# A change to a kernel

A Trainium2 kernel in Tile. Each change is traced through the code before it is run; then its result is given, and at the end why.

## The inputs

From the reference program:

~~~python
kernel_name = 'mk_decoder_postln_d2_seqx_r4_229e72'
~~~

The reference program's inputs, by name, type and shape:

~~~text
x: float32 [4, 512, 256]
ctx_1024: float32 [4, 1601, 256]
fside_1xSxS2_0: float32 [1, 512, 1601]
mask_BxS2_if1: int32 [4, 1601]
L0_attn_theta_K: float32 [256, 256]
L0_attn_theta_V: float32 [256, 256]
L0_attn_theta_Q: float32 [256, 256]
L0_attn_W0: float32 [256, 256]
L0_attn_b0: float32 [256]
L0_xattn_W1: float32 [256, 256]
L0_xattn_b1: float32 [256]
L0_xattn_W2: float32 [256, 256]
L0_xattn_b2: float32 [256]
L0_ffn_Wr: float32 [256, 8]
L0_ffn_br: float32 [8]
L0_ffn_Wi: float32 [8, 256, 1024]
L0_ffn_bi: float32 [8, 1024]
L0_ffn_Wg: float32 [8, 256, 1024]
L0_ffn_bg: float32 [8, 1024]
L0_ffn_Wo: float32 [8, 1024, 256]
L0_ffn_bo: float32 [8, 256]
L0_ffn_gamma: float32 [8, 256]
L0_ffn_beta: float32 [8, 256]
L1_attn_w_qkv: float32 [768, 256]
L1_attn_w_out: float32 [256, 256]
L1_xattn_Wq: float32 [256, 256]
L1_xattn_bq: float32 [256]
L1_xattn_Wk: float32 [256, 256]
L1_xattn_bk: float32 [256]
L1_xattn_Wv: float32 [256, 256]
L1_xattn_bv: float32 [256]
L1_xattn_Wo: float32 [256, 256]
L1_xattn_bo: float32 [256]
L1_ffn_ln_gamma: float32 [256]
L1_ffn_ln_beta: float32 [256]
L1_ffn_fc1_q: int32 [256, 1024]
L1_ffn_fc1_scales: float32 [2, 1024]
L1_ffn_fc1_bias: float32 [1024]
L1_ffn_fc2_q: int32 [1024, 256]
L1_ffn_fc2_scales: float32 [8, 256]
L1_ffn_fc2_bias: float32 [256]
~~~

## The kernel

This version passes the check below. Parts that the changes do not touch are left out, as marked.

~~~python
import math
from contextlib import ExitStack, contextmanager
import concourse.bass as bass
import concourse.tile as tile
from concourse import mybir
from concourse.masks import make_identity
from concourse._compat import with_exitstack
F32 = mybir.dt.float32
I32 = mybir.dt.int32
BF16 = mybir.dt.bfloat16
AF = mybir.ActivationFunctionType
ALU = mybir.AluOpType
AX = mybir.AxisListType
PSUM = bass.MemoryType.PSUM
P = 128
B, S, D = 4, 512, 256
S2 = 1601
NT = S // P
NKT = (S2 + P - 1) // P
KLAST = S2 - (NKT - 1) * P
E, FF = 8, 1024
NF = FF // P
NH, HD = 16, 16
# ... lines 24 to 29 left out
def kn_of(kt):
    return P if kt < NKT - 1 else KLAST
@with_exitstack
def decoder(ctx: ExitStack, tc: tile.TileContext, a: dict, out: bass.AP):
    nc = tc.nc
    persist = ctx.enter_context(tc.tile_pool(name="persist", bufs=1))
    small = ctx.enter_context(tc.tile_pool(name="small", bufs=4))
    psum = {}
    @contextmanager
    def psum_stage(n, pairs=3):
        with tc.tile_pool(name=f"psA{n}", bufs=pairs, space=PSUM) as pa:
            with tc.tile_pool(name=f"psB{n}", bufs=8 - 2 * pairs, space=PSUM) as pb:
                psum["A"], psum["B"] = pa, pb
                yield
    def wide():
        return psum["A"].tile([P, 2, 512], F32, tag="wide", name="wide")
    def bank():
        return psum["B"].tile([P, 512], F32, tag="bank", name="bank")
# ... lines 48 to 59 left out
    def weight(pool, name):
        src = a[name]
        t = pool.tile([P, 2, src.shape[1]], F32, tag=name, name=name)
        nc.sync.dma_start(t, src.rearrange("(c p) n -> p c n", p=P))
        return t
    def row(pool, name):
        n = a[name].shape[0]
# ... lines 67 to 69 left out
    def column(pool, name):
        src = a[name]
        t = pool.tile([P, src.shape[1]], F32, tag=name, name=name)
# ... lines 73 to 102 left out
    def rstd_newton(mv, n=NT):
        half = small.tile([P, NT], F32, tag="half", name="half")[:, :n]
        nc.vector.tensor_scalar(half, mv[:, :, 1], 1e-5, -0.5, ALU.add, ALU.mult)
        bits = small.tile([P, NT], I32, tag="bits", name="bits")[:, :n]
        nc.vector.tensor_scalar(bits, half.bitcast(I32), 1, None, ALU.logical_shift_right)
        rs = small.tile([P, NT], F32, tag="rstd", name="rstd")[:, :n]
        nc.vector.tensor_scalar(rs.bitcast(I32), bits, -1.0, float(0x9EF759DF), ALU.mult, ALU.add)
        for _ in range(3):
            part = small.tile([P, NT], F32, tag="part", name="part")[:, :n]
            nc.vector.tensor_tensor(part, rs, half, ALU.mult)
# ... lines 113 to 144 left out
    def transposed(src):
        ps = wide()
# ... lines 147 to 160 left out
    p2in = ph2in.enter_context(tc.tile_pool(name="p2in", bufs=1))
# ... lines 162 to 164 left out
    with (
        psum_stage(2, 2),
        tc.tile_pool(name="p1w", bufs=1) as p1w,
        tc.tile_pool(name="p1", bufs=2) as p1,
        ExitStack() as ordered,
    ):
# ... lines 171 to 179 left out
        ps = wide()
# ... lines 181 to 184 left out
        ps = bank()
        mm(ps[:, :D], [(ones, b0)])
        nc.vector.tensor_copy(b0b, ps[:, :D])
        w1 = weight(p2in, "w1")
        w2T = weight(p2in, "w2T")
        b1 = column(p2in, "b1")
        b2 = column(p2in, "b2")
        fs = p2in.tile([P, NT, S2], F32, tag="fs", name="fs")
        nc.sync.dma_start(fs, a["fside"].rearrange("o (t p) k -> p (o t) k", p=P))
        def load_ctxT(pool, b):
            t = pool.tile([P, 2, S2], F32, tag="ctxT", name="ctxT")
            nc.sync.dma_start(t, a["ctxT"][b].rearrange("(c p) k -> p c k", p=P))
            return t
        KHALF = (NKT + 1) // 2
        def load_ctx(b):
            ta = p2in.tile([P, KHALF, D], F32, tag="ctxa", name="ctxa")
            nc.sync.dma_start(ta, a["ctx"][b, : KHALF * P].rearrange("(t p) d -> p t d", p=P))
            tb = p2in.tile([P, NKT - KHALF, D], F32, tag="ctxb", name="ctxb")
            n = (NKT - 1) * P
            nc.sync.dma_start(
                tb[:, : NKT - 1 - KHALF, :],
                a["ctx"][b, KHALF * P : n].rearrange("(t p) d -> p t d", p=P),
            )
            nc.sync.dma_start(tb[:KLAST, NKT - 1 - KHALF, :], a["ctx"][b, n:])
            return [ta[:, k, :] for k in range(KHALF)] + [tb[:, k, :] for k in range(NKT - KHALF)]
        ctx_first = (load_ctxT(p2in, 0), load_ctx(0))
# ... lines 211 to 226 left out
        def ttt(b):
# ... lines 228 to 230 left out
            for n, w in (("kT", thK), ("qT", thQ)):
                ps = wide()
# ... lines 233 to 236 left out
                kq.append(t)
# ... lines 238 to 242 left out
            for i in range(NT):
                blk = slice(i * P, (i + 1) * P)
                n = slice(i * P, S)
                ps = wide()
# ... lines 247 to 256 left out
            for l in range(1, NLEV):
                pt = bank()
# ... lines 259 to 262 left out
                pa = bank()
# ... lines 264 to 270 left out
                pc = bank()
# ... lines 272 to 278 left out
            def out_of(j):
                ps = bank()
# ... lines 281 to 286 left out
            for j in range(NT):
                blk = slice(j * P, (j + 1) * P)
                ps = bank()
# ... lines 290 to 298 left out
                ps = bank()
# ... lines 300 to 304 left out
            yield
            to_xT(b)
        ordered.enter_context(tc.manual_schedule())
        going, waiting, turn = [ttt(0)], [1, 2, 3], 0
        while going:
            for g in list(going):
                if next(g, going) is going:
                    going.remove(g)
            turn += 1
            if waiting and len(going) < 2 and turn >= 7:
                going.append(ttt(waiting.pop(0)))
            if turn == 9:
                clear_rows()
    stage.enter_context(psum_stage(0))
    moe_w = ExitStack()
    pmw = moe_w.enter_context(tc.tile_pool(name="pmw", bufs=2, side="right"))
    prt = moe_w.enter_context(tc.tile_pool(name="prt", bufs=1, side="right"))
    rsm = moe_w.enter_context(tc.tile_pool(name="rsm", bufs=2, side="right"))
# ... lines 323 to 329 stand in the diff
                nc.gpsimd.indirect_dma_start(
                    t, None, a[name], bass.IndirectOffsetOnAxis(ap=e, axis=0)
                )
            ts.append(t)
        return ts
    def unordered(key, inst):
        tc.declare_no_dep(inst.ins, group=key, reason="rows of their own")
        tc.add_to_no_dep_group(key, inst.ins)
    wr = weight(prt, "Wr")
    br = row(prt, "br")
    cmoe = prt.tile([P, a["c_moe"].shape[1]], F32, tag="cmoe", name="cmoe")
    nc.sync.dma_start(cmoe, a["c_moe"])
    before = prt.tile([P, P], F32, tag="before", name="before")
    nc.sync.dma_start(before, a["c_before"])
    full = prt.tile([P, P], F32, tag="full", name="full")
    nc.gpsimd.memset(full, 1.0)
    fields, at_ = {}, 0
    for name, n in (("iota", E), ("base", E), ("more", NMORE), ("upto", E * E), ("dyn", NDYN), ("p", 2)):
# ... lines 348 to 357 left out
    expert_in = ("eWi", "eWg")
# ... lines 359 to 366 left out
    def first_of(p, sel):
        m = t4("tm")
        nc.vector.tensor_reduce(m, p, AX.X, ALU.max)
        at = t48("tat")
        nc.vector.tensor_tensor(at, p, bcE(m), ALU.is_equal)
        where = t48("twh")
        nc.vector.tensor_scalar(where, at, -16.0, None, ALU.mult)
# ... lines 374 to 379 left out
    def route(b):
        ps = bank()
# ... lines 382 to 419 left out
        ps = bank()
# ... lines 421 to 440 left out
        placed.append(rows)
# ... lines 442 to 444 left out
        picks.append(ws)
# ... lines 446 to 455 left out
    def blocks_left():
        ps = bank()
# ... lines 458 to 523 left out
    VW = HD + 1
    VROW = NH * VW + HD - 1
    vd = {b: tc.dram_tile((P, NKT * VROW), F32, name=f"vd{b}") for b in (2, 3)}
    with tc.tile_pool(name="p2", bufs=2) as p2, ExitStack() as ordered:
# ... lines 528 to 530 left out
        side = p2.tile([P, 2], F32, tag="side", name="side", bufs=1)
        ps = wide()
# ... lines 533 to 535 left out
        ps = bank()
# ... lines 537 to 539 left out
        ps = wide()
# ... lines 541 to 543 left out
        ps = bank()
        for c in range(2):
            mm(ps[:, c : c + 1], [(wT[:, o, c * P : (c + 1) * P], b21[:, o : o + 1]) for o in range(2)])
        nc.vector.tensor_copy(side, ps[:, :2])
        QSCALE = 1.0 / math.sqrt(D)
        parts = ((0, 1024), (1024, S2 - 1024))
# ... lines 550 to 552 left out
        def more_columns(b):
            if b < B:
                ctxTs[b] = load_ctxT(p2 if b % 2 else p2in, b)
        def queries(b):
            q = p2.tile([P, 2, S], F32, tag="q", name="q", bufs=1)
            ps = wide()
            for o in range(2):
                mm(ps[:, o, :], [(gram[:, c, o * P : (o + 1) * P], xT[b][:, c, :]) for c in range(2)])
            for o in range(2):
                nc.vector.tensor_scalar(
                    q[:, o, :], ps[:, o, :], side[:, o : o + 1], QSCALE, ALU.add, ALU.mult
                )
            qs[b] = q
        def scored(b, t):
            blk = slice(t * P, (t + 1) * P)
            sc = p2.tile([P, S2], F32, tag="sc", name="sc")
            mx = small.tile([P, 2], F32, tag="mx", name="mx")
            for h, (k0, kw) in enumerate(parts):
                ps = wide()
# ... lines 572 to 578 left out
                nc.vector.tensor_tensor_reduce(
                    out=sc[:, k0 : k0 + kw],
                    in0=flat[:, :kw],
                    in1=fs[:, t, k0 : k0 + kw],
# ... lines 583 to 593 left out
        def turned(b, t):
            sc = scs.pop((b, t))
            pT = p2.tile([P, NKT, P], F32, tag="pT", name="pT")
            for k0 in (0, 8):
                ps = wide()
                flat = ps.rearrange("p a n -> p (a n)")
                for kt in range(k0, min(k0 + 8, NKT)):
# ... lines 601 to 606 left out
                else:
                    n = NKT - 1 - k0
                    nc.vector.tensor_copy(
                        pT[:, k0 : NKT - 1, :], flat[:, : n * P].rearrange("p (k q) -> p k q", q=P)
                    )
                    nc.vector.tensor_copy(pT[:KLAST, NKT - 1, :], flat[:KLAST, n * P : (n + 1) * P])
            pTs[b, t] = pT
        def weighted(b, t):
            pT = pTs.pop((b, t))
            if t == 0:
                rs_[b] = p2.tile([P, NT, D], F32, tag="r", name="r", bufs=1)
            ps = bank()
            mm(ps[:, :D], [(pT[: kn_of(kt), kt, :], ctxns[b][kt][: kn_of(kt)]) for kt in range(NKT)])
            rs = small.tile([P, 1], F32, tag="rs", name="rs")
            nc.vector.reciprocal(rs, sums.pop((b, t)))
# ... lines 622 to 624 left out
        def closing(b):
            r = rs_.pop(b)
            mv = moments(r)
            rs = rstd_ln(mv)
            yield
            for t in range(NT):
                nc.vector.tensor_scalar(
                    x[b][:, t, :], r[:, t, :], mv[:, t, 0:1], rs[:, t : t + 1], ALU.subtract, ALU.mult
                )
            for _ in range(2):
                yield
            to_xT(b)
            for _ in range(2):
                yield
            yield from route(b)
            if b < B - 1:
                scatter(b)
        ordered.enter_context(tc.manual_schedule())
        tc.keep_in_program_order(nc.scalar.preload_act_table_set(EXP_AND_LN))
        more_columns(1)
        queries(0)
# ... lines 646 to 679 stand in the diff
        def tail():
            if tails and next(tails[0], tails) is tails:
                tails.pop(0)
        for i in range(len(steps) + 1):
            if i + 1 < len(steps):
                b, t = steps[i + 1]
                scored(b, t)
                if t == NT - 1:
                    more_columns(b + 2)
                    if b + 1 < B:
                        queries(b + 1)
# ... lines 691 to 696 stand in the diff
                weighted(b, t)
                if t == NT - 1:
                    if b + 1 < B:
# ... lines 700 to 712 stand in the diff
        assert not tails
        wrow, xrow, count = blocks_left()
        for f in values:
            f()
        ordered.close()
        scatter(B - 1, lambda inst: unordered("xs", inst))
    ph2in.close()
    late_w, late_a = ExitStack(), ExitStack()
    plw = late_a.enter_context(tc.tile_pool(name="plw", bufs=1))
    QS = 1.0 / math.sqrt(HD)
    p4a = late_a.enter_context(tc.tile_pool(name="p4a", bufs=1))
    mrow = tc.dram_tile((4 * B, S2), F32, name="mrow")
    live = p4a.tile([P, 4 * B], F32, tag="live", name="live")
    liveb = p4a.tile([P, B, 2], F32, tag="liveb", name="liveb")
    bob = p4a.tile([P, D], F32, tag="bob", name="bob")
    def const(pool, name, shape, queue):
        t = pool.tile(shape, F32, tag=name, name=name)
        queue.dma_start(t, a[name])
        return t
    qd = [tc.dram_tile((NH * 32, S), F32, name=f"qd{b}") for b in range(B)]
    ksd = [tc.dram_tile((NH * 32, S), F32, name=f"ksd{b}") for b in range(B)]
    kcd = [tc.dram_tile((NH * 32, S2), F32, name=f"kcd{b}") for b in range(B)]
    def by_head(t):
        return t.rearrange("(h r) n -> h r n", r=32)
    def behind(t, rows):
        nc.scalar.dma_start(by_head(t)[:, HD:, :], a[rows].rearrange("(h r) n -> h r n", r=HD))
    def group_tiles(pool, name, n):
# ... lines 740 to 750 stand in the diff
        for name in ("qkvQ", "qkvK", "xaQ", "xaK", "qkvV", "xaV", "outP", "xaO"):
            W[name] = weight(plw, name)
        bqc = column(plw, "bq")
        bkc = column(plw, "bk")
        bvc = column(plw, "bv")
        bo_x = row(plw, "xa_bo")
        def halves(kind, m):
            return (m,) if kind == "first" else (2 * m, 2 * m + 1)
        def weights_of(block, name, h):
            kind, m = block
            hs = halves(*block)
            if h < len(hs):
                e = m if kind == "first" else wrow[:, hs[h] : hs[h] + 1]
                loaded.setdefault((block, name), []).extend(
                    load_expert(e, (name,), p3 if name == "eWo" else pmw)
                )
        def rows_of(block):
            kind, m = block
            xb = p3.tile([P, 2, D], F32, tag="xb", name="xb", bufs=3)
            if kind == "first":
# ... lines 771 to 773 left out
            else:
                for h in range(2):
                    at = xrow[:, 2 * m + h : 2 * m + h + 1]
                    nc.gpsimd.indirect_dma_start(
                        xb[:, h, :], None, xs, bass.IndirectOffsetOnAxis(ap=at, axis=0)
                    )
            loaded[block, "x"] = xb
        def turned(block):
            xb = loaded[block, "x"]
            ps = bank()
# ... lines 784 to 791 left out
            loaded[block, "xT"] = xbT
        def first_half(block, nxt):
            xbT = loaded.pop((block, "xT"))
            g = p3.tile([P, NF, BLK], F32, tag="g", name="g")
            for name, func in (("eWi", AF.Gelu), ("eWg", AF.Sigmoid)):
                ws = loaded.pop((block, name))
                for i in range(2):
# ... lines 799 to 804 left out
                    pv = wide().rearrange("p a (h n) -> p (a h) n", n=width)
                    dst = part
                    if func == AF.Sigmoid:
                        dst = p3.tile([P, 4, BLK], F32, tag="sg", name="sg")
                        dst = dst.rearrange("p f (h n) -> p (f h) n", n=width)
                    for k, f in enumerate(fs_):
                        mm(
                            pv[:, k, :],
                            [
                                (w[:, c * FF + f * P : c * FF + (f + 1) * P], xbT[:, c, cols])
                                for c in range(2)
                            ],
                        )
                    for k, f in enumerate(fs_):
                        bias = w[:, 2 * FF + f : 2 * FF + f + 1]
                        nc.scalar.activation(dst[:, k, :], pv[:, k, :], func, bias=bias)
                    if func == AF.Sigmoid:
                        nc.vector.tensor_tensor(part, part, dst, ALU.mult)
                    if nxt and (nxt, name) not in first_loads:
                        weights_of(nxt, name, i)
            loaded[block, "g"] = g
        def second_half(block, nxt, after):
            wos, g, xb = (loaded.pop((block, n)) for n in ("eWo", "g", "x"))
            kind, m = block
            ps = bank()
            pv = ps.rearrange("p (h d) -> p h d", d=D)
            r = p3.tile([P, 2, D], F32, tag="rb", name="rb")
            for h in range(2):
                wo = wos[h % len(wos)]
                blk = slice(h * P, (h + 1) * P)
                mm(pv[:, h, :], [(g[:, f, blk], wo[:, f * D : (f + 1) * D]) for f in range(NF)])
                if len(wos) == 1 and h == 0:
                    continue
                hs = slice(0 if len(wos) == 1 else h, h + 1)
                k = hs.stop - hs.start
                nc.vector.tensor_tensor(r[:, hs], pv[:, hs], xb[:, hs], ALU.add)
                bo, gam, bet = (
                    wo[:, None, (NF + q) * D : (NF + q + 1) * D].to_broadcast([P, k, D]) for q in range(3)
                )
                nc.vector.tensor_tensor(r[:, hs], r[:, hs], bo, ALU.add)
                mv = moments(r[:, hs], k)
                rs = rstd_of(mv, eps12, k)
                for q in range(k):
                    nc.vector.tensor_scalar(
                        r[:, hs.start + q, :], r[:, hs.start + q, :], mv[:, q, 0:1], rs[:, q : q + 1],
                        ALU.subtract, ALU.mult,
                    )
                eng = nc.gpsimd if nxt else nc.vector
                eng.tensor_tensor(r[:, hs], r[:, hs], gam, ALU.mult)
                eng.tensor_tensor(r[:, hs], r[:, hs], bet, ALU.add)
                row = m * BLK if kind == "first" else E * BLK + (2 * m + h) * P
# ... lines 856 to 866 stand in the diff
            nc.scalar.dma_start(later, a["c_later"])
            ready["later"] = p4a.tile([P, 2 * P], BF16, tag="later", name="later")
            yield
            nc.gpsimd.tensor_copy(ready["later"], later)
            qt, ks = ready["qt"], ready["ks"] = [group_tiles(p4a, n, S) for n in ("qt", "ks")]
            at = qt + ks
            for i, k0 in enumerate(range(0, S2, 512)):
                kw = min(512, S2 - k0)
                for h in range(2):
                    nc.scalar.dma_start(at[2 * i + h][:, :kw], a["ctxT"][0, h * P : (h + 1) * P, k0 : k0 + kw])
            yield
            for i, k0 in enumerate(range(0, S2, 512)):
                kw = min(512, S2 - k0)
                if i < B - 1:
                    pair = [xT[1 + i][:, h, :] for h in range(2)]
                else:
                    pair = [p4a.tile([P, kw], F32, tag=f"turn{h}", name=f"turn{h}") for h in range(2)]
                for t, name in zip(pair, ("c_cos", "c_sin")):
                    nc.scalar.dma_start(t, a[name][:, k0 : k0 + kw])
                ready["turn", i] = pair
            yield
            for b in range(B):
                behind(qd[b], "c_rowq")
                behind(ksd[b], "c_rowks")
                yield
            for b in range(B):
                behind(kcd[b], "c_rowkc")
                yield
            ngs = ready["ngs"] = []
            for i in range(2 * NT):
                t = p4a.tile([P, 4, 32], F32, tag=f"ng{i}", name=f"ng{i}")
# ... lines 898 to 904 stand in the diff
                kw = min(401, S2 - k0)
                mi = p3.tile([4 * B, 401], I32, tag="mi", name="mi", bufs=1)[:, :kw]
                for b in range(B):
                    nc.sync.dma_start(
                        mi[4 * b : 4 * b + 4, :], a["mask"][b, k0 : k0 + kw].partition_broadcast(4)
                    )
                mf = p3.tile([4 * B, 401], F32, tag="mf", name="mf", bufs=1)[:, :kw]
                nc.vector.tensor_scalar(mf, mi, 0.0, MASKED, ALU.is_equal, ALU.mult)
                nc.sync.dma_start(mrow[:, k0 : k0 + kw], mf)
                nc.vector.tensor_reduce(any_[:, c : c + 1], mf, AX.X, ALU.max)
                yield
            for b in range(B):
                nc.scalar.dma_start(
                    by_head(kcd[b])[:, HD + 4, :], mrow[4 * b].partition_broadcast(NH)
                )
            yield
            left = p3.tile([4 * B, 1], F32, tag="left", name="left", bufs=1)
# ... lines 922 to 928 left out
            ps = bank()
            mm(ps[:, : 4 * B], [(ones16, dia)])
            nc.vector.tensor_copy(live, ps[:, : 4 * B])
            for b in range(B):
                nc.vector.tensor_scalar(liveb[:, b, :], bqc, live[:, 4 * b : 4 * b + 1], None, ALU.mult)
            yield
            ps = bank()
            mm(ps[0:1, :D], [(bvc[:, c : c + 1], W["xaO"][:, c, :]) for c in range(2)])
            nc.vector.tensor_tensor(bo_x, bo_x, ps[0:1, :D], ALU.add)
            yield
            ps = bank()
            mm(ps[:, :D], [(ones, bo_x)])
            nc.vector.tensor_copy(bob, ps[:, :D])
        loaded, ready = {}, {}
        for e in range(2):
            for name, t in zip(expert_in, expert_first[e]):
                loaded[("first", e), name] = [t]
        first_loads = set(loaded)
        def run(blocks, work):
# ... lines 948 to 957 stand in the diff
                if get(i + 1):
                    turned(get(i + 1))
                if i:
# ... lines 961 to 966 stand in the diff
        counts = {"f": iter(range(E)), "m": iter(range(NDYN // 2))}
        blocks = [({"f": "first", "m": "more"}[k], next(counts[k])) for k in order]
        def beside():
            ready["total"] = nc.values_load(count[0:1, 0:1], min_val=0, max_val=NDYN)
            yield from attention_first()
        more = beside()
        ordered.enter_context(tc.manual_schedule())
        run(blocks, more)
        for _ in more:
            pass
        ordered.close()
        def rest(m):
            if m < NDYN // 2:
                with tc.If(ready["total"] > 2 * m):
                    with tc.manual_schedule():
                        run([("more", m)], iter(()))
                    rest(m + 1)
        rest(11)
    moe_w.close()
    stage.close()
    with ExitStack() as s4:
        p4c = s4.enter_context(tc.tile_pool(name="p4c", bufs=1))
        p4 = s4.enter_context(tc.tile_pool(name="p4", bufs=2))
        ps2 = s4.enter_context(tc.tile_pool(name="ps2", bufs=3, space=PSUM))
        ps1 = s4.enter_context(tc.tile_pool(name="ps1", bufs=4, space=PSUM))
        psv = s4.enter_context(tc.tile_pool(name="psv", bufs=1, space=PSUM))
        s4.enter_context(tc.manual_schedule())
        LEAD = 4
        chunks = [(k, min(512, S2 - k)) for k in range(0, S2, 512)]
        NBIG = S2 // 512
        TAIL = S2 - NBIG * 512
        alone = []
        def spare():
# ... lines 1000 to 1008 stand in the diff
        def from_rows(tiles, dram, g):
            nc.sync.dma_start(tiles[g], dram[g * P : (g + 1) * P, :])
        units = [(b, g, cross) for cross in (False, True) for b in range(B) for g in range(NG)]
        index = {u: i for i, u in enumerate(units)}
        extras = [[] for _ in range(len(units) + 3)]
        quiet = [[] for _ in range(len(units) + 3)]
        starts = [[] for _ in range(len(units) + 3)]
        state = {}
        def raw_tile():
            return p4.tile([P, S + 1], F32, tag="raw", name="raw", bufs=4)[:, :S]
        def combined(b):
            ws = picks[b]
            def gather(y, t, k):
                i = (2 * b + k) * NT + t
                nc.gpsimd.indirect_dma_start(
                    y, None, ys, bass.IndirectOffsetOnAxis(ap=yrows[:, i : i + 1], axis=0)
                )
# ... lines 1026 to 1058 left out
        def self_rows(b, c):
# ... lines 1060 to 1065 left out
            def rows():
                for g in (2 * c, 2 * c + 1):
                    from_rows(kself, ksd[b], g)
                    from_rows(qt, qd[b], g)
            return [lambda: item("qkvK", ksd[b], 1.0), lambda: item("qkvQ", qd[b], QS)], rows
        def self_values(b):
            def item(k):
                ps = one()[:, :D]
                mm(ps, [(xT[b][:, c, k * P : (k + 1) * P], W["qkvV"][:, c, :]) for c in range(2)])
                dst = vself[b % 2][:, k, : NH * VW].rearrange("p (h r) -> p h r", r=VW)
                nc.scalar.copy(dst[:, :, :HD], ps.rearrange("p (h r) -> p h r", r=HD))
            return [lambda k=k: item(k) for k in range(NT)]
        def rotated(raw, n, ks, eng, tables=None):
            cos, sin = tables or (cosT[:, ks], sinT[:, ks])
            swp = p4.tile([P, S + 1], F32, tag="swp", name="swp")[:, :S]
            nc.vector.stream_shuffle(swp[:, :n], raw[:, :n], [i ^ 1 for i in range(32)])
            eng.tensor_tensor(raw[:, :n], raw[:, :n], cos[:, :n], ALU.mult)
            eng.tensor_tensor(swp[:, :n], swp[:, :n], sin[:, :n], ALU.mult)
            eng.tensor_tensor(raw[:, :n], raw[:, :n], swp[:, :n], ALU.add)
        going = []
        def flush(n):
            while len(going) > n:
                going.pop(0)()
        stream, chunk_tiles = [], []
        def chunk(n):
            while len(chunk_tiles) < min(n + 2, len(stream)):
# ... lines 1092 to 1097 left out
                chunk_tiles.append(t)
            return [chunk_tiles[n][:, h, :] for h in range(2)]
        def context(b, keys, values, here=None):
            def key(src, i, c, eng):
# ... lines 1102 to 1107 left out
                rotated(raw, kw, slice(k0, k0 + kw), eng, ready["turn", i] if here else None)
                going.append(lambda: to_rows(kcd[b], c, k0, kw, raw[:, :kw]))
            def value(src, k):
                kn, c0 = kn_of(k), (k % 4) * P
                ps = one()[:, :D]
                mm(ps[:kn], [(src()[c][:, c0 : c0 + kn], W["xaV"][:, c, :]) for c in range(2)])
                dst = vals[b % 2][:kn, k, : NH * VW].rearrange("p (h r) -> p h r", r=VW)
                nc.scalar.copy(dst[:, :, :HD], ps[:kn].rearrange("p (h r) -> p h r", r=HD))
            items = []
            for i in sorted({*keys, *values}):
                if here is None:
                    src = lambda n=len(stream): chunk(n)
                    stream.append((b, i))
                else:
                    src = lambda i=i: here[2 * i : 2 * i + 2]
                eng = nc.gpsimd if here is None else nc.vector
                if i in keys:
                    items += [lambda s=src, i=i, c=c: key(s, i, c, eng) for c in range(2)]
                if i in values:
                    items += [lambda s=src, k=k: value(s, k) for k in range(4 * i, min(4 * i + 4, NKT))]
            return items
        def cross_queries(b, c):
            def item():
# ... lines 1131 to 1137 left out
                going.append(lambda: to_rows(qd[b], c, 0, S, raw))
            def rows():
                flush(0)
                for g in (2 * c, 2 * c + 1):
                    from_rows(qt, qd[b], g)
# ... lines 1143 to 1145 left out
        def slot1(u, s):
            b, g, cross = u
            heads = (2, 3) if s % 2 == 0 else (0, 1)
# ... lines 1149 to 1152 left out
            kt = (kcross if cross else kself)[g]
            tiles = [
                (j, slice(j * 32, j * 32 + 32), ps1.tile([P, 512], F32, tag="one", name="one"))
                for j in heads
            ]
            if cross and i == 0:
                for t in range(NT):
                    for j, rows, ps in tiles:
                        mm(
                            ps[:, t * TAIL : (t + 1) * TAIL],
                            [(qt[g][rows, t * P : (t + 1) * P], kt[rows, NBIG * 512 :])],
# ... lines 1164 to 1174 left out
            for j, rows, ps in tiles:
                mm(ps, [(qt[g][rows, t * P : (t + 1) * P], kt[rows, c * 512 : (c + 1) * 512])])
            def reduce():
                for j, rows, ps in tiles:
                    if cross:
                        nc.vector.tensor_reduce(pm[:, t, j, c : c + 1], ps, AX.X, ALU.max)
                    else:
                        nc.vector.tensor_tensor_reduce(
                            out=ps,
                            in0=ps,
                            in1=diagq[:, 384 - t * P : 896 - t * P],
# ... lines 1186 to 1191 left out
                if s % 2 == 1 and c == (NBIG - 1 if cross else 0):
                    nc.vector.tensor_reduce(
                        ngs[(index[u] % 2) * NT + t][:, :, HD],
# ... lines 1195 to 1200 left out
        def subtracted(u):
            pt = one()
            for t in range(NT):
                ng = ngs[(index[u] % 2) * NT + t]
# ... lines 1205 to 1208 left out
            nc.vector.tensor_tensor(q2, qt[u[1]], pt, ALU.add)
            state["q2", u] = q2
        def scores(u, k, half, h):
            b, g, cross = u
            kn = kn_of(k) if cross else P
            kt, q2 = (kcross if cross else kself)[g], state["q2", u]
            ps = one() if u == units[-1] and half else spare()
            rows = slice((2 * half + h) * 32, (2 * half + h) * 32 + 32)
# ... lines 1217 to 1220 left out
        def exponents(u, k, half, pair):
            kn = kn_of(k) if u[2] else P
            ex = p4.tile([P, 2, S], F32, tag="ex", name="ex", bufs=4)
            if not u[2]:
                for ps in pair:
                    nc.tensor.matmul(
                        ps[:, k * P : (k + 1) * P], later_[:, :P], later_[:, P:], start=False, stop=True
# ... lines 1228 to 1230 left out
            state["ex", u, k, half] = ex
        def weighted(u, k, q0=0, q1=S):
            b, g, cross = u
            kn = kn_of(k) if cross else P
            n = NKT if cross else NT
            if k == 0 and q0 == 0:
                state["po"] = psv.tile([P, 512], F32, tag="po", name="po")
            for j in range(4):
                ex = state["ex", u, k, j // 2]
                c0 = (4 * g + j) * VW
                nc.tensor.matmul(
                    state["po"][j * 32 : j * 32 + 32, q0:q1],
                    (vals if cross else vself)[b % 2][:kn, k, c0 : c0 + 32],
# ... lines 1244 to 1249 left out
        def finish(u):
# ... lines 1251 to 1253 left out
            if g == 0:
                state["at"] = p4.tile([P, NT, D], F32, tag="at", name="at", bufs=1)
            at = state["at"]
            def divided():
# ... lines 1258 to 1262 left out
                nc.vector.reciprocal(rd, pv[:, :, :, HD])
                nc.vector.tensor_tensor(
                    at[:, :, g * 64 : (g + 1) * 64].rearrange("p t (j r) -> p t j r", r=HD),
                    pv[:, :, :, :HD],
                    rd[:, :, :, None].to_broadcast([P, NT, 4, HD]),
# ... lines 1268 to 1273 left out
            def turned(c):
# ... lines 1275 to 1277 left out
                for t in range(NT):
                    nc.tensor.transpose(
                        pt[:, t * P : (t + 1) * P], at[:, t, c * P : (c + 1) * P], ident
# ... lines 1281 to 1314 left out
        def dequantized(i):
            first, m = i < 4, i % 4
            def load():
                q = p4.tile([P, S + 1], I32, tag="raw", name="raw", bufs=4)[:, :S]
                sc = p4.tile([P, S + 1], F32, tag="swp", name="swp")[:, :S]
                if first:
# ... lines 1321 to 1332 left out
            def multiply():
                if first:
                    f1[m] = p4a.tile([P, S + 1], F32, tag=f"ks{m}", name=f"f1{m}")[:, :S]
                    dst = f1[m]
                else:
                    if m % 2 == 0:
                        t = p4a.tile([P, NT, NH * VW + HD - 1], F32, tag=f"vs{m // 2}", name=f"f2{m}")
# ... lines 1340 to 1342 left out
                q, sc = state.pop(("fc", i))
# ... lines 1344 to 1347 left out
        def bias_out():
            b2 = state["b2"] = p4a.tile([P, D], F32, tag="bob", name="b2")
# ... lines 1350 to 1373 left out
        def block(b):
            hidden = []
            def chunk_of(f):
                if not hidden:
                    if b % 2 == 0:
                        for g in range(3):
                            t = p4c.tile([P, S2 + 1], F32, tag=f"kc{g}", name=f"h{g}")
# ... lines 1381 to 1386 left out
            def first(f):
# ... lines 1388 to 1416 left out
            return [lambda f=f: first(f) for f in range(NF)], [lambda t=t: second(t) for t in range(NT)]
# ... lines 1418 to 1434 left out
        for b in range(1, B):
            i = index[b - 1, 0, False]
            summed, normal, turn = combined(b)
# ... lines 1438 to 1442 left out
            for c in range(2):
                items, rows = self_rows(b, c)
                extras[i + 1 + 2 * c] += (turn if c == 0 else []) + items
                starts[i + 2 + 2 * c].append(rows)
            extras[i + 2] += self_values(b)
        for b in range(B):
            i = index[b - 1, 0, True] if b else index[B - 1, 0, False]
            for c in range(2):
                items, rows = cross_queries(b, c)
                extras[i + (1 if b else 0) + 2 * c] += items
                starts[i + 2 + 2 * c].append(rows)
            for g in range(NG):
                starts[i + 1 + g].append(lambda b=b, g=g: from_rows(kcross, kcd[b], g))
        fetch, add, turn = combined(0)
        values1 = context(1, (), range(4))
        keys1 = context(1, range(4), ())
        chunk(0)
        vals.append(values_tile(p4c, "v1", NKT))
        for f in fetch:
            f()
        for f in first_sums:
            f()
        for f in context(0, (), range(4), here=qt + kself):
            f()
        nc.scalar.preload_act_table_set(EXP_AND_LN)
# ... lines 1468 to 1476 stand in the diff
        flush(0)
        for i, (n0, n1) in enumerate(((0, 4), (4, 6), (6, 7), (7, 8))):
            extras[i] = ([k1_, q1_, rows1] if i == 0 else []) + keys1[n0:n1] + extras[i]
        later = [context(2, range(4), ()), context(3, range(4), ())]
        for b in (2, 3):
            starts[index[b - 1, 1, True]].append(
                lambda b=b: nc.sync.dma_start(vals[b % 2].rearrange("p k r -> p (k r)"), vd[b])
            )
        for b, work in enumerate(later):
            for g in range(NG):
                n = -(-len(work) // (NG - g))
                extras[index[b, g, True]] += work[:n]
                work = work[n:]
        nothing = lambda: None
        quiet[index[1, 0, True]].append(bias_out)
        for b in range(B - 1):
            i = index[b, NG - 1, True] + 2
            steps, turn = block_input(b)
            quiet[i] += steps[:-1]
            extras[i + 1] += turn
            quiet[i + 2].append(steps[-1])
# ... lines 1498 to 1502 left out
        for i, u in enumerate(units):
            for f in starts[i]:
                f()
            nk = NKT if u[2] else NT
            work = extras[i]
            ran = 0
            alone.append(u)
            while done["n"] < ends1[u] + LEAD:
# ... lines 1511 to 1519 left out
            for k in range(nk):
                behind = (u, k - 1)
                if k == 0:
                    behind = (units[i - 1], (NKT if units[i - 1][2] else NT) - 1) if i else None
                filled = ran < len(work) and ran * nk < (k + 1) * len(work)
                if u == units[-1]:
                    pairs = [[scores(u, k, half, h) for h in range(2)] for half in range(2)]
                    for half in range(2):
                        next1()
                        exponents(u, k, half, pairs[half])
                        if quiet[i]:
                            quiet[i].pop(0)()
                    weighted(*behind)
                for half in range(2 if u != units[-1] else 0):
                    first = scores(u, k, half, 0)
                    reduce = next1()
                    exponents(u, k, half, (first, scores(u, k, half, 1)))
                    reduce()
                    if quiet[i]:
                        quiet[i].pop(0)()
                    if behind is None:
                        pass
                    elif not filled:
                        weighted(*behind, half * 256, half * 256 + 256)
                    elif half == 0:
                        weighted(*behind)
                while filled and ran < len(work) and ran * nk < (k + 1) * len(work):
                    work[ran]()
                    ran += 1
            while ran < len(work):
                work[ran]()
                ran += 1
            while quiet[i]:
                quiet[i].pop(0)()
        weighted(units[-1], NKT - 1)
        def ending():
            for work in (extras[len(units)], quiet[len(units)]):
                while work:
                    work.pop(0)()
                    yield
            steps, turn = block_input(B - 1, rstd_newton)
            for f in steps[:-1] + turn + steps[-1:]:
                f()
                yield
        firsts, seconds = zip(*(block(b) for b in range(B)))
        rest = ending()
        for work in (firsts[0], firsts[1], seconds[0], firsts[2], seconds[1], firsts[3], seconds[2], seconds[3]):
            if work is firsts[3]:
                for _ in rest:
                    pass
            for f in work:
                f()
                next(rest, None)
# ... lines 1573 to 1587 left out
def _constants():
# ... lines 1589 to 1596 left out
    lev.append(s <= t)
# ... lines 1598 to 1613 left out
    ks = np.zeros((4, 16, S), f)
    kc = np.zeros((4, 16, S2), f)
    blk = np.arange(S) // P
    for j in range(1, NT):
        q[:, j] = np.where(blk < j, f(-10000.0), f(0.0))
        ks[:, j] = blk == j
    q[:, 4] = 1.0
    ks[:, 0] = 1.0
    kc[:, 0] = 1.0
    c["c_rowq"], c["c_rowks"], c["c_rowkc"] = (np.tile(m.reshape(64, -1), (NG, 1)) for m in (q, ks, kc))
    inv = (f(1.0) / np.power(f(10000.0), np.arange(0, HD, 2, dtype=f) / f(HD))).astype(f)
    fr = (np.arange(S2, dtype=f)[:, None] * inv[None, :]).astype(f)
    em = np.concatenate([fr, fr], 1).T
    sgn = np.where(np.arange(HD) % 2 == 0, -1.0, 1.0)[:, None].astype(f)
# ... lines 1628 to 1630 left out
def _arrange(v):
    qkv = v["L1_attn_w_qkv"]
    o = {
# ... lines 1634 to 1650 left out
        "eWi": _expert_in(v["L0_ffn_Wi"], v["L0_ffn_bi"]),
        "eWg": _expert_in(v["L0_ffn_Wg"], v["L0_ffn_bg"]),
        "eWo": _expert_out(v["L0_ffn_Wo"], v["L0_ffn_bo"], v["L0_ffn_gamma"], v["L0_ffn_beta"]),
# ... lines 1654 to 1676 left out
def kernel(**inputs):
# ... lines 1678 to 1683 left out
    for name, v in arranged.items():
        v = np.ascontiguousarray(v)
        arrays[f"in_{name}"] = v
        aps[name] = nc.dram_tensor(f"in_{name}", v.shape, mybir.dt.from_np(v.dtype), kind="ExternalInput").ap()
# ... lines 1688 to 1692 left out
~~~

## The check

Each version is built for the chip and then run in the instruction-level simulator with its race detector on. The run must end, and the outputs must be finite and agree with the reference within bounds. A version can fail by a data race, a semaphore race, a deadlock, NaN or inf, wrong values, a read of memory that it has not written, or a refusal by the build. The simulator fills memory that was never written with NaN and refuses most reads of bytes that still belong to an earlier tile. Tile gives a tile its slot at its first write; tiles of one tag take their slots in the order in which the code first writes them, while other ready work may be reordered; a deadlock over slots is found when the kernel is built.

## Change 1, to the kernel above

~~~diff
--- before.py
+++ after.py
@@ -323,7 +323,9 @@
     def load_expert(e, names, pool):
         ts = []
         for name in names:
-            t = pool.tile([P, a[name].shape[1]], F32, tag=name, name=name)
+            t = pool.tile(
+                [P, a[name].shape[1]], F32, tag=name, name=name, bufs=3 if name == "eWo" else 2
+            )
             if isinstance(e, int):
                 nc.sync.dma_start(t, a[name][e * P : (e + 1) * P, :])
             else:
@@ -646,34 +648,34 @@
         scored(*steps[0])
         tails = []
         xaV = weight(p2, "xaV")
-        values, places = [], {}
-        def rows_of_values():
-            big = p2in.tile([P, NT * S2], F32, tag="fs", name="v23")
-            rest = p2in.tile([P, KHALF * D], F32, tag="ctxa", name="v2")
-            for i in range(NKT):
-                places[3, i] = big[:, i * VROW : (i + 1) * VROW]
-                j = NKT + i
-                places[2, i] = (
-                    big[:, j * VROW : (j + 1) * VROW] if i < 9 else rest[:, (i - 9) * VROW : (i - 8) * VROW]
-                )
-            for b_ in (2, 3):
-                nc.vector.memset(places[b_, NKT - 1], 0.0)
-            for t in (big[:, : 22 * VROW], rest[:, : 4 * VROW]):
-                t = t.rearrange("p (k r) -> p k r", r=VROW)
-                nc.vector.memset(t[:, :, NH * VW :], 0.0)
-                heads = t[:, :, : NH * VW].rearrange("p k (h r) -> p k h r", r=VW)
-                nc.vector.memset(heads[:, :, :, HD : HD + 1], 1.0)
+        values, places, halves = [], {}, []
+        def rows_of_values(first):
+            name, tag, n = ("v23", "fs", 22) if first else ("v2", "ctxa", 4)
+            t = p2in.tile([P, NT * S2 if first else KHALF * D], F32, tag=tag, name=name)
+            for i in range(n):
+                at = (3, i) if first and i < NKT else (2, i - NKT) if first else (2, 9 + i)
+                places[at] = t[:, i * VROW : (i + 1) * VROW]
+            nc.vector.memset(places[3 if first else 2, NKT - 1], 0.0)
+            t = t[:, : n * VROW].rearrange("p (k r) -> p k r", r=VROW)
+            nc.vector.memset(t[:, :, NH * VW :], 0.0)
+            heads = t[:, :, : NH * VW].rearrange("p k (h r) -> p k h r", r=VW)
+            nc.vector.memset(heads[:, :, :, HD : HD + 1], 1.0)
         def value(b, k):
             kn = kn_of(k)
-            ps = bank()[:, :D]
+            if not halves or len(halves) == 2:
+                halves[:] = [wide()]
+            else:
+                halves.append(halves[0])
+            ps = halves[0][:, len(halves) - 1, :D]
             mm(ps[:kn], [(ctxTs[b][:, c, k * P : k * P + kn], xaV[:, c, :]) for c in range(2)])
             dst = places[b, k][:kn, : NH * VW].rearrange("p (h r) -> p h r", r=VW)
             nc.scalar.copy(dst[:, :, :HD], ps[:kn].rearrange("p (h r) -> p h r", r=HD))
-            if b == 2 and k == NKT - 1:
+            if (b, k) == (2, 8):
                 nc.sync.dma_start(vd[2][:, : 9 * VROW], big_of(2, 0, 9))
+            if (b, k) == (3, NKT - 1):
+                nc.sync.dma_start(vd[3], big_of(3, 0, NKT))
+            if (b, k) == (2, NKT - 1):
                 nc.sync.dma_start(vd[2][:, 9 * VROW :], big_of(2, 9, NKT))
-            if b == 3 and k == NKT - 1:
-                nc.sync.dma_start(vd[3], big_of(3, 0, NKT))
         def big_of(b, k0, k1):
             first = places[b, k0]
             return bass.AP(first.tensor, first.offset, [first.ap[0], [1, (k1 - k0) * VROW]])
@@ -691,6 +693,8 @@
             tail()
             if i < len(steps):
                 turned(*steps[i])
+            else:
+                rows_of_values(True)
             tail()
             if i > 0:
                 b, t = steps[i - 1]
@@ -700,13 +704,14 @@
                         ctxns[b + 1] = load_ctx(b + 1)
                     tails.append(closing(b))
             tail()
-        values = [lambda b=b, k=k: value(b, k) for b in (2, 3) for k in range(NKT)]
-        for n in (0, 4, 0, 0, 0, 12, 0, 0, 0, 0, 0):
-            if n == 4:
+        order = [(2, k) for k in range(9)] + [(3, k) for k in range(NKT)]
+        order += [(2, k) for k in range(9, NKT)]
+        values = [lambda b=b, k=k: value(b, k) for b, k in order]
+        for n in (3, 0, 0, 0, 0, 0, 6, 0, 0, 0, 0, 0):
+            if len(values) < len(order):
                 tail()
-                rows_of_values()
-            else:
-                tail()
+            if len(values) == len(order) - 3 and len(places) == 22:
+                rows_of_values(False)
             for f in values[:n]:
                 f()
             values = values[n:]
@@ -740,11 +745,11 @@
         return [
             pool.tile([P, n + 1], F32, tag=f"{name}{g}", name=f"{name}{g}")[:, :n] for g in range(NG)
         ]
-    def values_tile(pool, name, n):
+    def values_tile(pool, name, n, eng=nc.gpsimd):
         t = pool.tile([P, n, NH * VW + HD - 1], F32, tag=name, name=name)
-        nc.gpsimd.memset(t[:, :, NH * VW :], 0.0)
+        eng.memset(t[:, :, NH * VW :], 0.0)
         heads = t[:, :, : NH * VW].rearrange("p k (h r) -> p k h r", r=VW)
-        nc.gpsimd.memset(heads[:, :, :, HD : HD + 1], 1.0)
+        eng.memset(heads[:, :, :, HD : HD + 1], 1.0)
         return t
     with tc.tile_pool(name="p3", bufs=2) as p3, ExitStack() as ordered:
         W = {}
@@ -856,11 +861,10 @@
                 nc.sync.dma_start(
                     ys[row : row + k * P, :].rearrange("(h p) d -> p h d", p=P), r[:, hs]
                 )
-                for half in range(2) if len(wos) == 1 else (h,):
-                    if nxt:
-                        weights_of(nxt, "eWo", half)
             if after:
                 rows_of(after)
+                for h in range(2):
+                    weights_of(after, "eWo", h)
         def attention_first():
             ready["diagq"] = const(p4a, "c_diagq", [P, 896], nc.scalar)
             later = p3.tile([P, 2 * P], F32, tag="c_later", name="c_later", bufs=1)
@@ -898,7 +902,6 @@
                 nc.gpsimd.memset(t, 0.0)
                 ngs.append(t)
             ready["vself"] = [values_tile(p4a, f"vs{i}", NT) for i in range(2)]
-            ready["vals"] = [values_tile(p4a, "v0", NKT)]
             yield
             any_ = p3.tile([4 * B, 4], F32, tag="any", name="any", bufs=1)
             for c, k0 in enumerate(range(0, S2, 401)):
@@ -948,10 +951,11 @@
             get = lambda i: blocks[i] if i < len(blocks) else None
             for b in blocks[:2]:
                 rows_of(b)
-            for name in ("eWi", "eWg", "eWo"):
-                for h in range(2):
-                    if (blocks[0], name) not in first_loads:
-                        weights_of(blocks[0], name, h)
+            for b in blocks[:2]:
+                for name in ("eWi", "eWg", "eWo") if b is blocks[0] else ("eWo",):
+                    for h in range(2):
+                        if (b, name) not in first_loads:
+                            weights_of(b, name, h)
             turned(blocks[0])
             for i, b in enumerate(blocks):
                 first_half(b, get(i + 1))
@@ -961,6 +965,8 @@
                     second_half(blocks[i - 1], b, get(i + 2))
                 elif get(2):
                     rows_of(get(2))
+                    for h in range(2):
+                        weights_of(get(2), "eWo", h)
                 next(work, None)
             second_half(blocks[-1], None, None)
         order = "ffmfmfmmfmfmmfmfmm" + "m" * 1
@@ -1000,9 +1006,11 @@
             return ps2.tile([P, 512], F32, tag="s2", name="s2")
         def one():
             return spare() if alone else ps1.tile([P, 512], F32, tag="one", name="one")
-        diagq, later_, qt, kself, ngs, vself, vals = (
-            ready[k] for k in ("diagq", "later", "qt", "ks", "ngs", "vself", "vals")
+        diagq, later_, qt, kself, ngs, vself = (
+            ready[k] for k in ("diagq", "later", "qt", "ks", "ngs", "vself")
         )
+        pv0 = s4.enter_context(tc.tile_pool(name="pv0", bufs=1, side="right"))
+        vals = [values_tile(pv0, "v0", NKT, nc.vector)]
         kcross = group_tiles(p4c, "kc", S2)
         def to_rows(dram, c, k0, kw, src):
             nc.sync.dma_start(by_head(dram)[8 * c : 8 * c + 8, :HD, k0 : k0 + kw], src)
@@ -1468,9 +1476,9 @@
         keys0 = context(0, range(4), (), here=qt + kself)
         (k0_, q0_), rows0 = self_rows(0, 0)
         (k1_, q1_), rows1 = self_rows(0, 1)
-        for f in keys0[0:2] + values1 + add + keys0[4:6] + turn:
+        for f in keys0[0:2] + values1[:8] + add + values1[8:] + turn + keys0[4:6]:
             f()
-        for f in (k0_, q0_, rows0, *self_values(0), *keys0[2:4], *keys0[6:8]):
+        for f in (k0_, q0_, rows0, *keys0[2:4], *keys0[6:8], *self_values(0)):
             f()
         cosT = const(p4c, "c_cos", [P, S2], nc.sync)
         sinT = const(p4c, "c_sin", [P, S2], nc.sync)
~~~

### Trace

1. Hunks in order:
- `load_expert`: tag "eWo" gets bufs=3, other names 2.
- `rows_of_values(first)`: split into the "fs" tile (22 rows of VROW) and the "ctxa" tile (4 rows). `value` now draws half of a `wide()` PSUM tile through the list `halves`. One of the three `vd` DMAs, that of `vd[2][:, : 9 * VROW]`, has a new trigger, (2, 8).
- Step loop: `rows_of_values(True)` runs where the last trip has no `turned`.
- Values loop: new `order`, new counts, new tail condition.
- `values_tile`: an `eng` argument.
- `second_half`: eWo loads for `nxt` leave the h loop; eWo for `after` is loaded after `rows_of(after)`.
- `attention_first`: tile "v0" removed.
- `run`: eWo of blocks 0 and 1 loaded up front; eWo of block 2 loaded in the `elif` branch.
- Stage 4: "v0" now in pool pv0, right side, memset on VectorE.
- Stage 4 start: `keys0`, `values1` and `self_values(0)` reordered.

2. Do the value rows keep their indices? NKT = 13 and VROW = 16*17+15 = 287. With first: i = 0..12 gives (3,0..12), and i = 13..21 gives (2,0..8). 22*287 = 6314, within NT*S2 = 6404. With not first: (2,9..12), 4*287 = 1148, within 7*256 = 1792. The zero memset takes (3,12) or (2,12), and both exist in their own call. All bytes that `big_of` reads are written: tails and ones by memset, HD columns by `value`, and row 12's upper partitions by the zero memset.

3. Are the old "fs" and "ctxa" tiles finished? The last `scored` runs at i = len(steps)-2, so `rows_of_values(True)` at i = len(steps) comes after the last read of `fs`. The last `weighted` reads ctxa at i = len(steps). The second call waits for the next loop. Closed by order.

4. Does the values loop reach its calls? `order` holds 9+13+4 = 26. Trip 1: values has 26, no tail, 3 values (2,0..2). Trip 2: 23 left, tail, 23 == 26-3 and len(places) == 22, so `rows_of_values(False)`; places becomes 26. Trips 3 to 6: tail, and 26 != 22, so no second call. Trip 7: six values, (2,3..8), and the first `vd[2]` DMA fires at (2,8). Then 17 remain after `blocks_left()`. Tails: 11 trips of 12, as many as the former 11, so `assert not tails` sees the same count.

5. Can the half-used `wide()` tile starve others? After 3 values the second wide tile has half 0 written and waits for value 4 in trip 7. The tag has 3 slots under `psum_stage(0)`. In between `closing(3)` reaches `to_xT`, whose helper `transposed` shows one `wide()` per call; `route` uses `bank()`. The body of `to_xT` is left out, but 2*512 columns is just the whole of xT[b], one tile. Two free slots cover this. The halves lie 2 KiB apart, in two banks, so a ScalarE copy of one does not meet the TensorE write of the other.

6. `halves` is also the name of a later function in the same scope. `value` is last called before the `def halves` line runs, and the function is not used before it. No clash.

7. Does SBUF grow? eWo is (8+3)*256 floats, 11264 bytes, one slot more in p3. "v0" leaves p4a: 13*287*4 = 14924 bytes. The total falls while p3 is open. In stage 4 the same 14924 bytes return on the right after `moe_w.close()`. No space question.

8. How many eWo tiles are wanted at once? `run` with order "ffmfmf...": block 0 = first 0, block 1 = first 1, block 2 = more 0. `first_loads` holds only eWi and eWg, so the initial loop loads eWo for blocks 0 and 1: `halves` gives one index each, hence tiles T0 and T1. Trip i = 0: `first_half` loads only eWi and eWg for block 1, then `turned`. With i = 0 the branch is `elif get(2)`: `rows_of(get(2))`, then `for h in range(2): weights_of(get(2), "eWo", h)`. Block 2 is "more", hs has two members, so T2 and T3 are both written. Slots: T0, T1, T2 fill three. T3 needs a fourth.

9. Who frees a slot for T3? T0 and T1 are popped only in `second_half`. T0's is `second_half(blocks[0], blocks[1], blocks[3])` at i = 1, after T3's load in program order. T3's load is `nc.gpsimd.indirect_dma_start`, since `e` is `wrow[...]` and not an int. Could it simply wait on its queue until T0 is done? T0 is read there by the matmuls, by the VectorE add of `bo`, and by `eng.tensor_tensor(r[:, hs], r[:, hs], gam, ALU.mult)` and the `bet` add, where `eng = nc.gpsimd if nxt else nc.vector`. `nxt` is block 1, so `eng` is GpSimd. T0's last readers therefore stand behind T3's load on the same engine.

10. Can that order change? The run is inside `ordered.enter_context(tc.manual_schedule())`, whose name and use fix the written order; its body is not shown. The Trainium skill, on its TensorE page, states that GpSimd's queue is strict first in, first out, so a later multiply cannot pass a load held by its wait. GpSimd waits for T0's release, and the release waits for GpSimd. T1 is released later still, and T2 belongs to block 2. No other slot comes free. The cycle is over slots, which the build finds.

11. Did the former order avoid this? It loaded eWo for `nxt` inside `second_half`, after the reads by `gam` and `bet` of the half just finished, so each new tile followed its slot's last reader. The three-slot version would also meet later pairs: at i = 6 blocks 5, 6 and 7 want 1+2+2 tiles.

12. Stage 4 order: is `qt`/`kself` data overwritten early? `rows0` writes qt[0..1] and kself[0..1]; `keys0[0:2]` reads qt[0..1], `keys0[4:6]` reads kself[0..1], and both stand in the first loop. `keys0[2:4]` and `keys0[6:8]` read qt[2..3] and kself[2..3], which `rows0` leaves alone. `values1[:8]` then `values1[8:]` keeps chunk order. `vals` is built before `vals.append` and before the first `value`, and VectorE memset to SBUF is legal.

13. Weighing: the value rows, PSUM halves, space and stage 4 order close. The eWo demand of four tiles on three slots, with the release behind the waiting load on GpSimd, is met in the first trip of `run` and does not depend on data. The remaining doubt is whether `manual_schedule` lets the GpSimd multiplies move ahead. The forecast is a deadlock, reported at build.

Verdict before the run: it deadlocks (chance of passing: 9 in 100).

### Result

The version deadlocked.

~~~text
DeadlockException: Deadlock detected!
Tile eWo_3058 (needed by I-3061, InstDMACopy from kernel.py::332) is waiting for a slot of tag 'eWo' (without tag= or offset=, a tile's tag is its name) of pool 'p3' (bufs=3); all of that tag's slots are held by eWo_2972, eWo_2974, eWo_3054.
If the tiles on a line above must be live at the same time, raise bufs= for their tag or give some of them another tag.
  line 1697, in kernel: with tile.TileContext(nc) as tc:
~~~

## Trying a fix

Steps 8 to 10 found this: eWo_2972, eWo_2974 and eWo_3054 are T0, T1 and T2 on the three slots, and waiting eWo_3058 is T3. This repair refills a slot only after its last reader, at the `after` loads too, which run three blocks ahead.

~~~diff
--- before.py
+++ after.py
@@ -770,4 +770,9 @@
                     load_expert(e, (name,), p3 if name == "eWo" else pmw)
                 )
+        out_left = []
+        def load_out(n):
+            for b, h in out_left[:n]:
+                weights_of(b, "eWo", h)
+            del out_left[:n]
         def rows_of(block):
             kind, m = block
@@ -862,8 +867,7 @@
                     ys[row : row + k * P, :].rearrange("(h p) d -> p h d", p=P), r[:, hs]
                 )
+                load_out(1)
             if after:
                 rows_of(after)
-                for h in range(2):
-                    weights_of(after, "eWo", h)
         def attention_first():
             ready["diagq"] = const(p4a, "c_diagq", [P, 896], nc.scalar)
@@ -952,9 +956,10 @@
             for b in blocks[:2]:
                 rows_of(b)
-            for b in blocks[:2]:
-                for name in ("eWi", "eWg", "eWo") if b is blocks[0] else ("eWo",):
-                    for h in range(2):
-                        if (b, name) not in first_loads:
-                            weights_of(b, name, h)
+            out_left[:] = [(b, h) for b in blocks for h in range(len(halves(*b)))]
+            for name in ("eWi", "eWg"):
+                for h in range(2):
+                    if (blocks[0], name) not in first_loads:
+                        weights_of(blocks[0], name, h)
+            load_out(2)
             turned(blocks[0])
             for i, b in enumerate(blocks):
@@ -966,6 +971,5 @@
                 elif get(2):
                     rows_of(get(2))
-                    for h in range(2):
-                        weights_of(get(2), "eWo", h)
+                    load_out(1)
                 next(work, None)
             second_half(blocks[-1], None, None)
~~~

At most three eWo tiles are held: two loaded at the start, one in the `elif`, then one after each tile's last read. A block needs at most two, and loads keep block order, so its weights are present when `second_half` pops them. The three slots and the look-ahead stay, and no space is added. The remaining risk is a second fault, hidden so far, in the value rows, the right-side v0 or the stage 4 order. Chance of passing: 84 in 100.

The patched version passed the check.

The run confirms that the patched build no longer deadlocks and that its outputs pass; it was not run on a chip. It cures the fault, but "The three slots and the look-ahead stay" is only half true: `bufs=3` stays, while the `after` loads no longer fetch a whole block three ahead. Each freed slot now takes the next tile in block order. The other hunks passed together and were not tested one by one.

## Why change 1 failed

The deciding rule comes from `bufs` and the written order: a load placed before the last reads of every tile that holds its slots can wait for a release that only later work gives. Before the change, `weights_of(nxt, "eWo", half)` stood in `second_half` after the `gam` and `bet` reads of the tile just used, so a slot was free or about to be freed. The link through GpSimd is likely, since the message names the slots and the waiting load, but not the readers that hold them.

On a chip. The build stops while the instructions are being ordered, so no program exists and nothing reaches a chip.

The trace in hindsight. The forecast was right, by the right cause. Steps 8 and 9 decided it. Step 8 is false in "`first_half` loads only eWi and eWg for block 1": `first_loads` already holds both for ("first", 1), so at i = 0 it loads nothing; the count of eWo tiles is not touched.

Step 10 rested on a guess that `manual_schedule` holds the written order; the deadlock agrees with it. Step 5 rested on left-out bodies of `to_xT` and `route`. The patched version keeps the value-row, PSUM and stage 4 changes, so those closings held in the simulator.

To carry over. When tile loads of one tag are moved earlier under a fixed order, count at each load its own tile and the earlier tiles whose last read is written after it, with two-tile blocks counted twice, and compare with `bufs`; check also whether the release's last reader stands behind the waiting load on the same engine.
